# A change to a kernel

A Trainium2 kernel in raw Bass. Each change is traced through the code before it is run; then its result is given, and at the end why.

## The inputs

From the reference program:

~~~python
kernel_name = 'mk_sandwich_d1_jaxref_r4_050e3d'
_drawn_inputs = setup_inputs
def setup_inputs(seed: int=0):
    np.random.seed(seed)
    _w = jnp.asarray
    def _L0_attn_setup():
        import jax, jax.numpy as jnp
        import numpy as np
        H = 1024
        D = H // 4
        key = jax.random.key(seed)
        k1, k2, k3, k4, k5 = jax.random.split(key, 5)
        x = jax.random.normal(k1, (4, 1024, H), dtype=jnp.float32)
        s_in = 1.0 / np.sqrt(H)
        Wqkv = jax.random.normal(k2, (H, 3 * D), dtype=jnp.float32) * s_in
        bqkv = jax.random.normal(k3, (3 * D,), dtype=jnp.float32) * 0.01
        Wo = jax.random.normal(k4, (D, H), dtype=jnp.float32) * (1.0 / np.sqrt(D))
        bo = jax.random.normal(k5, (H,), dtype=jnp.float32) * 0.01
        return {'x': x, 'Wqkv': Wqkv, 'bqkv': bqkv, 'Wo': Wo, 'bo': bo}
    _L0_attn_in = _L0_attn_setup()
    def _L0_ffn_setup():
        import jax, jax.numpy as jnp
        import numpy as np
        D = 1024
        F = 2752
        B, S = (4, 512)
        key = jax.random.key(seed)
        k_x, k_g, k_u, k_d = jax.random.split(key, 4)
        scale = 0.02
        return {'x': jax.random.normal(k_x, (B, S, D), dtype=jnp.float32), 'W_gate': jax.random.normal(k_g, (F, D), dtype=jnp.float32) * scale, 'W_up': jax.random.normal(k_u, (F, D), dtype=jnp.float32) * scale, 'W_down': jax.random.normal(k_d, (D, F), dtype=jnp.float32) * scale}
    _L0_ffn_in = _L0_ffn_setup()
    _d = {'L0_attn_x': _L0_attn_in['x'], 'L0_attn_Wqkv': _L0_attn_in['Wqkv'], 'L0_attn_bqkv': _L0_attn_in['bqkv'], 'L0_attn_Wo': _L0_attn_in['Wo'], 'L0_attn_bo': _L0_attn_in['bo'], 'L0_ffn_W_gate': _L0_ffn_in['W_gate'], 'L0_ffn_W_up': _L0_ffn_in['W_up'], 'L0_ffn_W_down': _L0_ffn_in['W_down']}
    _x0 = _d['L0_attn_x']
    _d['L0_attn_x'] = jax.random.normal(jax.random.fold_in(jax.random.key(seed), 1), (1, 2048, 1024), dtype=_x0.dtype)
    del _x0
    return _d
def setup_inputs(seed=0):
    import zlib
    import numpy as np
    out = dict(_drawn_inputs(seed))
    spreads = {}
    factors = {}
    for name, (base, spread) in spreads.items():
        noise = np.random.default_rng([zlib.crc32(name.encode()), seed]).standard_normal(out[name].shape)
        drawn = base * np.exp(spread * noise) if base else spread * noise
        out[name] = jnp.asarray(drawn.astype(out[name].dtype))
    for name, factor in factors.items():
        out[name] = (out[name] * factor).astype(out[name].dtype)
    return out
~~~

## The kernel

This version passes the check below. Parts that the changes do not touch are left out, as marked.

~~~python
import concourse.bass as bass
from concourse import mybir
F32 = mybir.dt.float32
F32R = mybir.dt.float32r
ACT = mybir.ActivationFunctionType
ALU = mybir.AluOpType
AX = mybir.AxisListType
P = 128
S = 2048
C = 1024
D = 256
F = 2752
EPS = 1e-5
BANK = 512
KC = C // P
KD = D // P
WT = 3 * KD
TILES = S // P
BLOCK = 512
TPB = BLOCK // P
BLOCKS = S // BLOCK
FULL = F // P
REST = F - FULL * P
HALF = C // BANK
# ... lines 25 to 30 left out
KH = KC // 2
PASSES = 2
# ... lines 33 to 40 left out
LNT = TILES - TPB
A11, A12, A22, S1, S2, S3, S4 = range(7)
# ... lines 43 to 47 left out
T_OF = {1: TT3, 2: TT2, 3: TT1, 5: TT4}
Q_OF = {0: Q11, 4: Q21, 6: Q22}
DT_PLACE = (0, 2, 3, 1)
# ... lines 51 to 82 left out
def step_alloc(P_, s, x=0):
# ... lines 84 to 109 left out
SQ = 32
WGT = KP + 1 - EARLY
SUMS = 2 * TPB + 3
# ... lines 113 to 115 left out
def transformer_block(nc, x, xt, wqkv, bqk, bv, wo, bo, wffn, out):
    KB = 1024
    base = -(-nc.sbuf_base // 64) * 64
    def at(name, kb, shape, dt=F32):
        return nc.alloc_sbuf_tensor_at(name, [P] + shape, dt, offset=base + int(kb * KB))
# ... lines 121 to 123 left out
    xn_t = at("xn_t", 80, [2, KC, BLOCK], F32R)
    rows_first = at("rows_first", 0, [TPB, C])
    x_tile = at("x_tile", 16, [TPB, C])
    wqkv_raw = at("wqkv_raw", 48, [WT, KC, P])
    xt_f32 = at("xt_f32", 112, [KC, BLOCK])
# ... lines 129 to 133 left out
    wqk = at("wqk", 156, [2, KC, 2 * D], F32R)
    wv = at("wv", 188, [KC, 2, D], F32R)
# ... lines 136 to 147 left out
    xc = [at(f"xc{i}", 16 * i, [2, KH, BLOCK], F32R) for i in range(7)]
    xc_raw = [at(f"xc_raw{i}", 16 * i + 8, [KH, BLOCK]) for i in range(7)]
    last_w = at("last_w", 0, [2 * KP, 2, BLOCK], F32R)
    last_res = at("last_res", 88, [TPB, C])
    y_all = at("y_all", 112, [4, TPB, BANK])
# ... lines 153 to 157 left out
    gs = at("gs", 118, [4, BLOCK])
    hs = at("hs", 128, [8, BLOCK])
# ... lines 160 to 166 stand in the diff
    w_raw = at("w_raw", 160, [RING, BLOCK])
    slots = at("slots", 176, [SLOTS, 2, BLOCK], F32R)
# ... lines 169 to 184 left out
    neg_mean = tiny("neg_mean", [TPB])
    row_sum = tiny("row_sum", [1])
# ... lines 187 to 194 stand in the diff
    hsp_dram = nc.dram_tensor("hsp_dram", [PASSES, PRODS, KP, P, BLOCK], F32)
    stats_dram = nc.dram_tensor("stats_dram", [BLOCKS, 2, BLOCK], F32)
    sem = nc.alloc_semaphore
    class Norm:
        def __init__(self, name, places):
            self.places = places
            self.stats = tiny(name + "_stats", [places, 2, 6])
            self.moments = tiny(name + "_moments", [2, places])
            self.var_eps = tiny(name + "_var_eps", [places])
            self.rstd = tiny(name + "_rstd", [places])
# ... lines 205 to 209 left out
    norm_a = Norm("norm_a", 1)
    norm_l = Norm("norm_l", 1)
# ... lines 212 to 217 left out
    x_half_loaded = [sem(f"x_half_loaded{h}") for h in range(HALF)]
# ... lines 219 to 232 left out
    a_ready, a_copied, a_normed = sem("a_ready"), sem("a_copied"), sem("a_normed")
    x_res_loaded, x1_ready = sem("x_res_loaded"), sem("x1_ready")
# ... lines 235 to 241 stand in the diff
    s1_done, s2_done, s3_done, s4_done = sem("s1_done"), sem("s2_done"), sem("s3_done"), sem("s4_done")
    xc_high, a11_low, xc_low = sem("xc_high"), sem("a11_low"), sem("xc_low")
# ... lines 244 to 254 left out
    res_loaded = [sem(f"res_loaded{i}") for i in range(TPB)]
    last_res_loaded = sem("last_res_loaded")
    yn_done, y_summed, out_stored = sem("yn_done"), sem("y_summed"), sem("out_stored")
    def cols(i, width=P):
        return bass.ds(i * width, width) if type(i) is not int else slice(i * width, (i + 1) * width)
# ... lines 260 to 263 left out
    def source(n):
        P_, key = ORDER[n]
# ... lines 266 to 270 left out
        if j in T_OF:
            return tt[:, T_OF[j], :]
        return w_raw[:, 4 * pair_buffer(p) + Q_OF[j], :]
    def operand(n, part):
        if resident(ORDER[n]):
            return last_w[:, 2 * (ORDER[n][1][1] - (PRODS - 1) * KP) + ORDER[n][1][2], part, :]
        return slots[:, RING_OF[n] % SLOTS, part, :]
    def piece(tile, h, part=None):
# ... lines 279 to 284 stand in the diff
    def wait_xc_high(engine, P_, slot, h):
        engine.wait_ge(xc_high, 14 * P_ + 2 * XC_HIGH_ORDER.index(slot) + h + 1)
    def wait_xc_low(engine, P_, slot):
        if slot == A11:
            engine.wait_ge(a11_low, 2 * P_ + 2)
        else:
            engine.wait_ge(xc_low, 12 * P_ + 2 * XC_LOW_ORDER.index(slot) + 2)
    def wd_of(k):
        return wd_first[:] if k < EARLY else w_raw[:, 4 * (k % 2):4 * (k % 2) + 4, :]
    def x1_of(t):
        return x1n[:, t - (TILES - 2), :] if t >= TILES - 2 else x1_tile[t % 2][:]
# ... lines 296 to 305 left out
    with nc.Block() as block:
        @block.sync
        def _(sp):
            for h in range(HALF):
# ... lines 310 to 312 left out
            def load_rows(b, dst, loaded):
                rows = x[b * BLOCK:(b + 1) * BLOCK, :].rearrange("(p i) c -> p i c", i=TPB)
                sp.dma_start(dst[:], rows).then_inc(loaded, 16)
            def load_wqkv(m):
                sp.dma_start(wqkv_raw[:, m, :, :], wqkv[m]).then_inc(wqkv_loaded[m], 16)
            def store_stats(b):
                sp.wait_ge(norm_x.rstd_done, b * TPB + TPB)
                for part, stat in ((0, norm_x.moments[:, 0, :]), (1, norm_x.rstd[:, :])):
                    sp.dma_start(stats_dram[b, part, :].rearrange("(p i) -> p i", i=TPB),
                                 stat).then_inc(stats_stored, 16)
            def block_normed(b):
                sp.wait_ge(xt_normed, b * KC)
# ... lines 325 to 327 left out
            def load_transposed(b, h):
                k = cols(h, KC // 2)
# ... lines 330 to 336 left out
            def load_wd(k):
                for h in range(HALF):
# ... lines 339 to 362 left out
            for b in range(2, BLOCKS):
                if b == BLOCKS - 1:
# ... lines 365 to 370 left out
                if b < BLOCKS - 1:
# ... lines 372 to 376 left out
            block_normed(BLOCKS - 1)
# ... lines 378 to 386 left out
            def store_x1(t):
# ... lines 388 to 390 left out
                sp.dma_start(x1_dram[t * P:(t + 1) * P, :], x1_of(t)).then_inc(x1_stored, 16)
# ... lines 392 to 402 left out
                                 pair_quarters(p, h)).then_inc(w_loaded[buffer], 16)
# ... lines 404 to 409 stand in the diff
            def store_cols(b):
                sp.wait_ge(cols_ready, TPB * b + TPB)
                if b > 0:
# ... lines 413 to 442 stand in the diff
            load_residual(1)
            store_wdt(EARLY)
# ... lines 445 to 453 stand in the diff
                k = EARLY + t - 1
# ... lines 455 to 466 left out
                if t == TILES - 1:
                    sp.wait_ge(pt_ready, 4 * TILES)
                    sp.dma_start(x_last[:], x[(TILES - 2) * P:TILES * P, :].rearrange(
                        "(i p) c -> p i c", i=2)).then_inc(x_res_loaded, 16)
# ... lines 471 to 482 stand in the diff
                if t == WGT + 2:
# ... lines 484 to 486 left out
            sp.wait_ge(wgt_stored, 48)
            load_pair(1)
# ... lines 489 to 495 stand in the diff
                    sp.dma_start(hsp_dram[P_, :, k, :, :].rearrange("s p n -> p s n"),
# ... lines 497 to 504 left out
            def load_operand(n):
# ... lines 506 to 508 left out
                elif n == FIRST_DOWN[0]:
                    sp.wait_ge(w_low, pair_last(0, PAIRS - 2, range(PRODS)) + 1)
                elif n == FIRST_DOWN[0] + RING // 2:
                    sp.wait_ge(w_low, pair_last(0, PAIRS - 1, range(PRODS)) + 1)
                if key[0] == "r":
                    r = key[1]
                    part = wrt_dram[:, :] if r == 3 else wffn[0, :, r % 2 * BLOCK:(r % 2 + 1) * BLOCK]
                elif key[0] == "d":
                    i, k = key[1] // KP, key[1] % KP
                    kind, q = D_WEIGHT[i]
                    if key[2] == 0:
                        part = hsp_dram[P_, i, k, :, :]
                    elif kind == "q":
                        part = down_quarters(k, q // 2)[:, q % 2, :]
                    else:
                        part = wdt_dram[DT_PLACE[q], k, :, :]
                else:
                    p, j = key
                    if j in T_OF:
                        part = wgt_dram[T_OF[j], p, :, :]
                    else:
                        part = pair_quarters(p, Q_OF[j] // 2)[:, Q_OF[j] % 2, :]
# ... lines 531 to 551 stand in the diff
                    load_pair(p + 2)
                if p == 0:
                    store_x1(TILES - 2)
                    store_x1(TILES - 1)
                elif p + 1 < PAIRS:
                    store_sums(p + 1)
                i = late_tile(p, LATE_STORE)
                if i is not None:
                    for g in range(2):
                        store_late(i, g, res[:, 1, cols(g, BLOCK)].rearrange("p (k t) -> p k t", k=KH))
                i = late_tile(p, LATE_LOAD)
                if i is not None:
                    if i == 0:
                        sp.wait_ge(x1_stored, 16 * TILES)
                    sp.wait_ge(xq_stored, 32 * (LNT + i))
# ... lines 567 to 577 left out
            for n in range(FIRST_DOWN[0] + 10, ALLOCS):
                P_, key = ORDER[n]
                after = ORDER[n - lead] if n - lead >= FIRST_DOWN[0] else (0, None)
                if P_ == 0:
# ... lines 582 to 587 left out
                    if key == ("d", 20, 0):
                        sp.wait_ge(xq_stored, 32 * TILES)
# ... lines 590 to 593 left out
                    if key == ("d", 24, 0):
                        load_xc(1, A22, 1, 1)
                    if key == ("d", 26, 0):
                        load_xc(1, S2, 1, 0)
                    if key == ("d", 28, 0):
                        load_xc(1, S3, 0, 0)
                    if key == ("d", 30, 0):
                        load_xc(1, S4, 0, 1)
                    if key == ("d", 40, 0):
                        sp.wait_ge(wgt_stored, 16 * (PAIRS + 1))
                        for i in range(TPB):
                            load_res(0, 0, i, i)
                if P_ == 1:
# ... lines 607 to 632 left out
                    if key == ("d", 20, 0):
                        sp.wait_ge(slot_used, used(1, (MIXED, 6)))
                        sp.dma_start(last_res[:], x1_dram[S - BLOCK:S, :].rearrange(
# ... lines 636 to 642 left out
            for i in range(TPB):
                for h in range(HALF):
# ... lines 645 to 651 stand in the diff
            pool.memset(minus_half[:], -0.5)
            pool.memset(eps[:], EPS).then_inc(scalars_set, 1)
# ... lines 654 to 657 left out
            def rstd(norm, n, i):
                pool.wait_ge(norm.moments_done, n + 1)
                pool.tensor_tensor(norm.var_eps[:, i:i + 1], norm.moments[:, 1, i:i + 1], eps[:],
                                   ALU.add).then_inc(norm.eps_added, 1)
                pool.wait_ge(norm.eps_added, n + 1)
                pool.tensor_tensor(norm.rstd[:, i:i + 1], norm.var_eps[:, i:i + 1], minus_half[:],
                                   ALU.pow).then_inc(norm.rstd_done, 1)
            def sum_x1(t):
                pool.wait_ge(x_res_loaded, x_res_count(t))
                pool.wait_ge(a_normed, t + 1)
                pool.tensor_tensor(x1_of(t), x1_of(t), x_res_of(t), ALU.add).then_inc(x1_ready, 1)
            for n in range(2 * TPB):
                rstd(norm_x, n, n % TPB)
# ... lines 671 to 684 left out
            for b in range(1, BLOCKS - 1):
                for i in range(TPB):
                    rstd(norm_x, b * TPB + (TPB + i), i)
                pool.wait_ge(xt_low, (b + 1) * 2 * TPB)
                down_sums(b - 1)
            pool.wait_ge(xt_normed, (BLOCKS - 1) * KC)
# ... lines 691 to 696 left out
            def pair_sums(p, buffer=None, between=None):
# ... lines 698 to 703 left out
                if n > 0:
                    pool.wait_ge(wgt_stored, 16 * (n + (n > 1)))
# ... lines 706 to 708 left out
                if between is not None:
                    rstd(norm_a, between, 0)
                last_sum(p, raw, n)
            def three_sums(raw, n):
                pool.tensor_tensor(tt[:, TT1, :], w_raw[:, raw + Q12, :], w_raw[:, raw + Q11, :],
                                   ALU.subtract).then_inc(t_ready, 1)
                pool.tensor_tensor(tt[:, TT3, :], w_raw[:, raw + Q22, :], w_raw[:, raw + Q12, :],
                                   ALU.subtract).then_inc(t_ready, 1)
                pool.wait_ge(t_ready, 4 * n + 1)
                pool.tensor_tensor(tt[:, TT2, :], w_raw[:, raw + Q22, :], tt[:, TT1, :],
                                   ALU.subtract).then_inc(t_ready, 1)
            def last_sum(p, raw, n):
                if p > 1:
                    pool.wait_ge(w_low, pair_alloc(0, p - 1, 5) + 1)
                pool.wait_ge(t_ready, 4 * n + 3)
# ... lines 724 to 734 stand in the diff
                pool.tensor_tensor(a12, a12, a11, ALU.subtract).then_inc(xs_done, 1)
            def pool_low(n):
                pool.wait_ge(w_high, n + 1)
                pool.tensor_tensor(operand(n, LOW), source(n), operand(n, HIGH).bitcast(F32),
# ... lines 739 to 744 stand in the diff
                    rstd(norm_l, t - 3, 0)
                    pool.wait_ge(x1n_done, t - 2)
                if t > 2 and EARLY + t - 1 < KP:
                    down_sums(EARLY + t - 1)
                if t == WGT + 1:
                    pair_sums(1, pair_buffer(0))
# ... lines 751 to 771 stand in the diff
            def clear_rest(P_):
                if P_ == 0:
                    pool.wait_ge(slot_used, used(0, ("r", 1)))
                pool.memset(h_rest[0:REST, :, :], 0.0).then_inc(rest_cleared, 1)
            def hidden_sums(P_, k):
                n = 4 * KP * P_ + 4 * k
                if k < KP - 1:
                    a12, a22 = hs[:, HA12, :], hs[:, HA22, :]
                    pool.wait_ge(c11_done, P_ * (PAIRS // 2) + k + 1)
                    pool.wait_ge(h_done, h_count(P_, 2 * k + 1, 2))
                else:
                    a12, a22 = h_rest[:, 0, :], h_rest[:, 1, :]
# ... lines 784 to 787 left out
                pool.tensor_tensor(hs[:, HS1, :], hs[:, HA21, :], a22, ALU.add).then_inc(s_done, 1)
                pool.wait_ge(s_done, n + 1)
                pool.tensor_tensor(hs[:, HS2, :], a22, hs[:, HS3, :], ALU.subtract).then_inc(s_done, 1)
# ... lines 791 to 793 left out
                pool.tensor_tensor(hs[:, HS4, :], a12, hs[:, HS2, :], ALU.subtract).then_inc(s_done, 1)
            def sum_y(P_, T, i):
                n = 8 * P_ + 4 * T + i
                pool.wait_ge(yn_done, n + 1)
                if P_ == 1 and T == 1:
                    pool.wait_ge(last_res_loaded, 16)
                    rows = last_res[:, i, :]
                else:
                    place = (1, 2, 3, 1)[i] if T else i
                    count = (16, 32, 32, 32)[place] if P_ == 0 and T else 16
                    if P_ == 0 and T and i == 3:
# ... lines 805 to 811 stand in the diff
            def rstd_y(P_, T, i):
                rstd(norm_y, 8 * P_ + 4 * T + i, i)
            def out_block(P_, T):
                rstd_y(P_, T, 0)
                for i in range(1, TPB):
                    rstd_y(P_, T, i)
# ... lines 818 to 823 stand in the diff
            sum_x1(TILES - 1)
            for p in range(PAIRS):
# ... lines 826 to 829 left out
                if late_tile(p, LATE_STATS) is not None:
                    rstd(norm_l, LNT + late_tile(p, LATE_STATS), 0)
# ... lines 832 to 846 left out
        @block.scalar
        def _(act):
# ... lines 849 to 888 left out
            with act.Fori(0, BLOCKS - 1) as b:
                qk_out(b)
                act.wait_ge(xt_normed, b * KC + KC // 2)
                for i in range(TPB):
                    xt_piece(b * TPB + i, i, 0)
                    if i == 0:
                        act.wait_ge(xt_normed, b * KC + KC)
# ... lines 896 to 901 left out
            qk_out(BLOCKS - 1)
            def q_split(t):
                if type(t) is not int or t > 0:
                    act.wait_ge(s_ready, t * 4)
                else:
                    act.wait_ge(q_copied, KD * BLOCKS)
# ... lines 908 to 924 left out
            def evict_late(i, g):
                act.wait_ge(xq_ready, 2 * i + g + 1)
                act.copy(res[:, 1, cols(g, BLOCK)].rearrange("p (k t) -> p k t", k=KH),
                         ps[:, late_bank(g), :].rearrange("p (k t) -> p k t", k=KH)).then_inc(xq_evicted, 1)
            def high(n):
# ... lines 930 to 938 left out
                elif key[0] == "r":
# ... lines 940 to 942 left out
                        act.wait_ge(rest_t_ready, 1)
                else:
# ... lines 945 to 952 stand in the diff
            def next_high(n):
                high_from[0] = max(high_from[0], n)
# ... lines 955 to 959 left out
            def split_high(P_, slot):
                for h in range(2):
                    split_high_half(P_, slot, h)
            def split_high_half(P_, slot, h):
# ... lines 964 to 970 stand in the diff
            def attend(t):
# ... lines 972 to 978 left out
                if t == TILES - 1:
                    act.wait_ge(xs_stored, 64 * TPB)
                    act.wait_ge(xq_stored, 32 * LNT)
# ... lines 982 to 986 left out
            first = (BLOCKS - 1) * TPB
# ... lines 988 to 1004 left out
            split_high(0, A22)
# ... lines 1006 to 1011 left out
            def copy_m1(P_, p):
                gp = P_ * PAIRS + p
                act.wait_ge(slot_used, used(P_, (p, 0)))
                if gp == 0:
                    act.wait_ge(xq_stored, 32 * LNT)
# ... lines 1017 to 1023 stand in the diff
                    act.wait_ge(c11_done, P_ * (PAIRS // 2) + p // 2)
# ... lines 1025 to 1031 left out
            def gates(P_):
                for key in gate_order(P_):
# ... lines 1034 to 1036 left out
                    if p == "r":
# ... lines 1038 to 1042 left out
                        if P_ == 0 and j < 3:
                            split_high(0, (S1, S3, S4)[j])
# ... lines 1045 to 1056 left out
                    if early and j == 0:
                        split_high(0, S2)
# ... lines 1059 to 1062 left out
                    if P_ == 0 and j == 5:
                        for g, stage in enumerate((LATE_NORM, LATE_MORE)):
                            if late_tile(p, stage) is not None:
                                evict_late(late_tile(p, stage), g)
            def copy_out(P_, i, k):
# ... lines 1068 to 1073 left out
                act.copy(y_all[:, dst, k, :], ps[:, (4, 0, 4)[i - 1] + k, :]).then_inc(d_copied, 1)
            def downs(P_):
                for i in range(PRODS if P_ == 0 else PRODS - 1):
                    for k in range(KP):
# ... lines 1078 to 1080 left out
                        if P_ == 0:
                            if i == 1 and 5 <= k < 11:
                                split_high_half(1, (A11, A12, A22)[(k - 5) // 2], (k + 1) % 2)
                            if i == 2 and k in (7, 8):
                                split_high_half(1, S1, (k + 1) % 2)
                            if i == 3 and 5 <= k < 9:
                                split_high_half(1, (S3, S2)[(k - 5) // 2], (k + 1) % 2)
                            if i == 4 and k in (7, 8):
                                split_high_half(1, S4, (k + 1) % 2)
            gates(0)
            downs(0)
            for i in range(TPB):
                act.wait_ge(slot_used, used_step(0, STEPS - 1))
                act.copy(y_all[:, YC21, i, :], ps[:, 4 + i, :]).then_inc(c21_copied, 1)
            gates(1)
            downs(1)
            for i in range(TPB):
                act.wait_ge(mean_negated, i + 1)
                for h in range(HALF):
# ... lines 1100 to 1103 left out
        def _(dve):
# ... lines 1105 to 1109 left out
            def moments(norm, i):
                dve.bn_aggr(norm.moments[:, :, i], norm.stats[:, i, :, :]).then_inc(norm.moments_done, 1)
# ... lines 1112 to 1133 left out
            def scale(b, k):
                dve.wait_ge(xt_centred, b * KC + (k + 1 - KC))
# ... lines 1136 to 1158 left out
            def project(b, more):
# ... lines 1160 to 1171 left out
                for k in range(1, KC):
                    centre(b + 1, k)
                for k in range(KC):
# ... lines 1175 to 1182 left out
            for h in range(HALF):
# ... lines 1184 to 1186 left out
            moments(norm_x, 0)
            def x_moments(i):
                x_stats(i)
                stats_in(norm_x, i)
                moments(norm_x, i)
# ... lines 1192 to 1208 left out
            for i in range(TPB):
# ... lines 1210 to 1213 left out
                moments(norm_x, i)
            split_wqk(3)
            dve.wait_ge(bqkv_loaded, 32)
            with dve.Fori(0, BLOCKS - 2) as b:
                project(b, True)
            project(BLOCKS - 2, False)
            dve.wait_ge(wo_high, 1)
            low(wo_sb[:, LOW, :, :], wo_raw[:], wo_sb[:, HIGH, :, :]).then_inc(wo_low, 1)
            k_split(BLOCKS - 1)
# ... lines 1223 to 1243 left out
            def pt_split(t, g, bank):
                dve.wait_ge(pt_high, t * 4 + (g + 1))
                k = slice(4 * g, 4 * g + 4)
                low(probs_t[:, LOW, k, :], ps[:, bank, :].rearrange("p (k t) -> p k t", k=4),
# ... lines 1248 to 1254 stand in the diff
            def a_stats(t):
                dve.wait_ge(a_copied, t * 2 + 2)
                if t > 0:
                    dve.wait_ge(norm_a.moments_done, t)
                row_stats(norm_a, 0, x1_of(t))
                stats_in(norm_a, t)
# ... lines 1261 to 1264 left out
            def a_norm(t):
                normed(norm_a, t, 0, x1_of(t), a_normed)
            def a_moments(t):
                if t > 0:
                    dve.wait_ge(a_normed, t)
                moments(norm_a, 0)
# ... lines 1271 to 1282 left out
            def split_low(P_, slot):
                for h in range(2):
                    split_low_half(P_, slot, h)
            def split_low_half(P_, slot, h):
                wait_xc_high(dve, P_, slot, h)
                if P_ == 1 and slot in (A22, S3):
                    dve.wait_ge(s2_done, h + 1)
                if P_ == 1 and slot == S2:
                    dve.wait_ge(s4_done, h + 1)
                low(piece(xc[slot], h, LOW), piece(xc_raw[slot], h),
# ... lines 1293 to 1300 stand in the diff
                dve.wait_ge(s1_done, h + 1)
                dve.wait_ge(s3_done, h + 1)
                dve.tensor_tensor(piece(xc_raw[S2], h), piece(xc_raw[A22], h), piece(xc_raw[S3], h),
                                  ALU.subtract).then_inc(s2_done, 1)
            def x1_norm(t, g):
                u = t - 3
                if g == 1:
                    dve.wait_ge(x1_ready, u + 1)
                    row_stats(norm_l, 0, x1_of(u))
                if g == 2:
# ... lines 1311 to 1327 stand in the diff
                    ot_split(t - 2)
# ... lines 1329 to 1351 left out
            first = (BLOCKS - 1) * TPB
# ... lines 1353 to 1377 left out
            def rest_mult(P_, b):
                dve.wait_ge(rest_silued, 2 * P_ + b + 1)
                rows = slice(REST, P)
                dve.tensor_tensor(h_rest[rows, b, :], h_rest[rows, b, :], ps[rows, 2 + b, :],
# ... lines 1382 to 1390 left out
            def post(P_, p, j):
# ... lines 1392 to 1402 left out
                if j == 3:
                    if is_up(p):
# ... lines 1405 to 1411 stand in the diff
                    dve.wait_ge(u3_done, gp + 1)
# ... lines 1413 to 1440 left out
            def late_norm(p, j):
                i = late_tile(p, LATE_STATS)
                if i is not None and j == 0:
                    dve.wait_ge(late_loaded, 16 * i + 16)
                    row_stats(norm_l, 0, res[:, 1, :])
                if i is not None and j == 1:
                    stats_in(norm_l, LNT + i)
                    moments(norm_l, 0)
                i = late_tile(p, LATE_NORM)
                if i is not None and j == 0:
                    normed(norm_l, LNT + i, 0, res[:, 1, :], x1n_done)
# ... lines 1452 to 1464 left out
            def gates(P_):
                for place, key in enumerate(gate_order(P_)):
                    n = ALLOC[P_, key]
                    p, j = key
                    if P_ == 1:
                        if place < 2 * TPB:
                            (y_stats, y_moments)[place % 2](0, 1, place // 2)
                        if place % 2 and 3 <= place < 2 * TPB + 3:
                            y_norm(0, 1, (place - 3) // 2)
                    if p == "r":
# ... lines 1475 to 1478 left out
                        if P_ == 0 and j < 3:
                            split_low(0, (S1, A22, S2)[j])
# ... lines 1481 to 1484 left out
                    if P_ == 0 and p == 0:
                        if j == 4:
                            split_low(0, S3)
# ... lines 1488 to 1511 left out
            def y_norm(P_, T, i):
                dve.wait_ge(norm_y.rstd_done, 8 * P_ + 4 * T + i + 1)
# ... lines 1514 to 1583 left out
        def _(pe):
# ... lines 1585 to 1694 left out
            pe.wait_ge(k_low, KD * BLOCKS)
# ... lines 1696 to 1704 left out
            def rest(P_, r):
                n = ALLOC[P_, ("r", r)]
                slot = (A11, A12, S1, A22)[r]
                pe.wait_ge(w_low, n + 1)
                wait_xc_low(pe, P_, slot)
# ... lines 1710 to 1726 left out
            pe.wait_ge(a_copied, HALF * (last_tile - 1))
            project_output(0)
            project_output(1)
            def product(P_, p, j):
# ... lines 1731 to 1740 left out
                if p == 1 and j == 0:
                    if P_ == 0:
                        pe.wait_ge(a_copied, HALF * TILES)
# ... lines 1744 to 1772 left out
            def transpose_late(i, g):
                p = 4 * i + LATE_NORM + g
                if g == 0:
                    pe.wait_ge(x1n_done, LNT + i + 1)
                pe.wait_ge(u2_done, p + 1)
                transposes(4 * (p % 2) + 1, KH * g, res[:, 1, :], KH).then_inc(xq_ready, 1)
            def gates(P_):
                for p, j in gate_order(P_):
# ... lines 1781 to 1786 left out
                    if P_ == 0 and p == 0 and j == 0:
                        pe.wait_ge(ot_low, TILES)
                        pe.wait_ge(a_copied, HALF * last_tile)
# ... lines 1790 to 1829 left out
def kernel(**inputs):
# ... lines 1831 to 1845 left out
    for h in range(HALF):
        part = down[:, h * BANK:(h + 1) * BANK]
# ... lines 1848 to 1871 left out
~~~

## The check

Each version is built for the chip and then run in the instruction-level simulator with its race detector on. The run must end, and the outputs must be finite and agree with the reference within bounds. A version can fail by a data race, a semaphore race, a deadlock, NaN or inf, wrong values, a read of memory that it has not written, or a refusal by the build. The simulator fills memory that was never written with NaN and refuses most reads of bytes that still belong to an earlier tile.

## Change 1, to the kernel above

~~~diff
--- before.py
+++ after.py
@@ -160,7 +160,7 @@
     x1n = at("x1n", 128, [2, C])
     res = at("res", 144, [TPB, C])
     h_rest = at("h_rest", 144, [2, BLOCK])
-    x_cols = at("x_cols", 176, [KC, P // SQ, TPB, SQ])
+    x_cols = at("x_cols", 176, [2, P // SQ, KH, TPB, SQ])
     first_a1 = at("first_a1", 148, [2, KH, P])
     first_a2 = at("first_a2", 200, [2, KH, P])
     tt = at("tt", 152, [4, BLOCK])
@@ -187,8 +187,8 @@
     inv_sum = tiny("inv_sum", [1])
     ps = nc.alloc_psum_tensor("ps", [P, 8, BANK], F32)
     x1_dram = nc.dram_tensor("x1_dram", [S, C], F32)
-    xq_dram = nc.dram_tensor("xq_dram", [PASSES, 2, 2, P, KH, BLOCK], F32)
-    xs_dram = nc.dram_tensor("xs_dram", [4, P, KH, BLOCK], F32)
+    xq_dram = nc.dram_tensor("xq_dram", [PASSES, 2, 2, P, TPB, KH, P], F32)
+    xs_dram = nc.dram_tensor("xs_dram", [4, P, TPB, KH, P], F32)
     wdt_dram = nc.dram_tensor("wdt_dram", [4, KP, P, BLOCK], F32)
     wgt_dram = nc.dram_tensor("wgt_dram", [4, PAIRS, P, BLOCK], F32)
     wrt_dram = nc.dram_tensor("wrt_dram", [P, BLOCK], F32)
@@ -235,7 +235,8 @@
     x1_stored, x1n_done = sem("x1_stored"), sem("x1n_done")
     cols_ready = sem("cols_ready")
     xq_ready, xq_evicted, xq_stored = sem("xq_ready"), sem("xq_evicted"), sem("xq_stored")
-    xp_loaded, xs_done, xs_stored, t1_loaded = sem("xp_loaded"), sem("xs_done"), sem("xs_stored"), sem("t1_loaded")
+    xp_loaded = [sem("xp_loaded0"), sem("xp_loaded1")]
+    xs_done, xs_stored, t01_loaded = sem("xs_done"), sem("xs_stored"), sem("t01_loaded")
     wdt_ready, wdt_stored = sem("wdt_ready"), sem("wdt_stored")
     wgt_stored = sem("wgt_stored")
     xc_loaded = [sem(f"xc_loaded{i}") for i in range(7)]
@@ -279,6 +280,10 @@
         if part is None:
             return tile[:, 2 * h:2 * h + 2, :]
         return tile[:, part, 2 * h:2 * h + 2, :]
+    def first_part(i, n):
+        if i % 2:
+            return tt[:, n, :].rearrange("p (k t) -> p k t", k=KH)
+        return (first_a1, first_a2)[n // 2][:, n % 2, :, :]
     XC_HIGH_ORDER = (A11, A12, A22, S1, S3, S2, S4)
     XC_LOW_ORDER = (A12, S1, A22, S3, S2, S4)
     POOL_LOWS = 4
@@ -404,6 +409,8 @@
             def store_sums(p):
                 sp.wait_ge(t_ready, 4 * sum_rank(p) + 4)
                 sp.dma_start(wgt_dram[:, p, :, :].rearrange("q p n -> p q n"), tt[:]).then_inc(wgt_stored, 16)
+            def load_sums(p):
+                sp.dma_start(tt[:], wgt_dram[:, p, :, :].rearrange("q p n -> p q n")).then_inc(t01_loaded, 16)
             def store_rest_sum():
                 sp.wait_ge(rest_t_ready, 1)
                 sp.dma_start(wrt_dram[:, :], w_raw[:, Q12, :]).then_inc(wgt_stored, 16)
@@ -413,30 +420,35 @@
                     sp.wait_ge(xq_stored, 128 * b)
                 for g in range(2):
                     for a in range(P // SQ):
-                        sp.dma_start(xq_dram[b // 2, b % 2, g, :, :, cols(a)].rearrange(
-                                         "(b j) k n -> j k b n", j=SQ),
-                                     x_cols[a * SQ:(a + 1) * SQ, KH * g:KH * g + KH, :, :, :].rearrange(
-                                         "j k b u i -> j k b (u i)")).then_inc(xq_stored, 16)
+                        sp.dma_start(xq_dram[b // 2, b % 2, g, :, a, :, :].rearrange("(b j) k n -> j b (k n)", j=SQ),
+                                     x_cols[a * SQ:(a + 1) * SQ, g, :, :, :, :].rearrange(
+                                         "j b k u i -> j b (k u i)")).then_inc(xq_stored, 16)
             def store_late(i, g, tile):
                 sp.wait_ge(xq_evicted, 2 * i + g + 1)
                 if g == 0:
                     sp.wait_ge(xq_stored, 32 * (LNT + i))
-                sp.dma_start(xq_dram[1, 1, g, :, :, cols(i)], tile).then_inc(xq_stored, 16)
+                sp.dma_start(xq_dram[1, 1, g, :, i, :, :], tile).then_inc(xq_stored, 16)
+            def load_columns(slot, part):
+                for k in range(KH):
+                    sp.dma_start(xc_raw[slot][:, k, :].rearrange("p (a n) -> p a n", a=TPB),
+                                 part[:, :, k, :]).then_inc(xc_loaded[slot], 16)
             def load_xc(P_, slot, block, g):
-                sp.dma_start(xc_raw[slot][:], xq_dram[P_, block, g]).then_inc(xc_loaded[slot], 16)
+                load_columns(slot, xq_dram[P_, block, g])
             def load_first_sum(slot):
-                sp.dma_start(xc_raw[slot][:], xs_dram[(S1, S2, S3, S4).index(slot)]).then_inc(xc_loaded[slot], 16)
+                load_columns(slot, xs_dram[(S1, S2, S3, S4).index(slot)])
             def load_first(i):
-                sp.wait_ge(xq_stored, 256)
-                if i > 0:
-                    sp.wait_ge(xs_stored, 64 * i)
-                for block, tile in enumerate((first_a1, first_a2)):
-                    for g in range(2):
-                        sp.dma_start(tile[:, g, :, :], xq_dram[0, block, g, :, :, cols(i)]).then_inc(xp_loaded, 16)
+                if i == 0:
+                    sp.wait_ge(xq_stored, 256)
+                elif i == 1:
+                    sp.wait_ge(wgt_stored, 48)
+                else:
+                    sp.wait_ge(xs_stored, 64 * (i - 1))
+                for n in range(4):
+                    sp.dma_start(first_part(i, n), xq_dram[0, n // 2, n % 2, :, i, :, :]).then_inc(xp_loaded[i % 2], 16)
             def store_first_sums(i):
                 sp.wait_ge(xs_done, 4 * i + 4)
-                for j, part in enumerate((first_a2[:, 1], first_a1[:, 0], first_a2[:, 0], first_a1[:, 1])):
-                    sp.dma_start(xs_dram[j, :, :, cols(i)], part).then_inc(xs_stored, 16)
+                for j, n in enumerate((3, 0, 2, 1)):
+                    sp.dma_start(xs_dram[j, :, i, :, :], first_part(i, n)).then_inc(xs_stored, 16)
             load_residual(0)
             load_wd(EARLY)
             load_wd(EARLY + 1)
@@ -445,9 +457,14 @@
             for t in range(2, TILES):
                 if SUMS <= t < SUMS + TPB:
                     load_first(t - SUMS)
+                if t >= 6 and t % TPB == 2:
+                    store_cols(t // TPB - 1)
+                if SUMS < t < SUMS + TPB:
+                    store_first_sums(t - SUMS - 1)
                 if t == TILES - 1:
                     sp.wait_ge(q_low, TILES)
                     load_xc(0, A11, 0, 0)
+                    store_first_sums(TPB - 1)
                     sp.wait_ge(s_ready, 4 * TILES)
                     load_xc(0, A12, 0, 1)
                     load_xc(0, A22, 1, 1)
@@ -471,12 +488,9 @@
                     sp.wait_ge(xs_stored, 64 * TPB)
                     sp.wait_ge(pv_ready, TILES)
                     load_first_sum(S1)
+                    load_sums(0)
                     load_first_sum(S3)
                     load_first_sum(S2)
-                if t >= 6 and t % TPB == 2:
-                    store_cols(t // TPB - 1)
-                if SUMS <= t < SUMS + TPB:
-                    store_first_sums(t - SUMS)
                 store_x1(t - 2)
                 if t < TILES - 2:
                     load_residual(t)
@@ -489,7 +503,7 @@
             sp.wait_ge(a_copied, HALF * TILES)
             load_first_sum(S4)
             sp.wait_ge(w_low, pair_last(0, 0, T_OF) + 1)
-            sp.dma_start(tt[:], wgt_dram[:, 1, :, :].rearrange("q p n -> p q n")).then_inc(t1_loaded, 16)
+            load_sums(1)
             def spill(P_, k):
                 sp.wait_ge(s_done, 4 * KP * P_ + 4 * k + 4)
                 if k < KP - 1:
@@ -531,21 +545,19 @@
                 sp.dma_start(w_raw[:, tile_of(n), :], part).then_inc(tile_loaded[tile_of(n)], 16)
             def row_block(block, i):
                 return slice(block * BLOCK + i * P, block * BLOCK + (i + 1) * P)
-            def column_rows(dram, block, i):
-                rows = dram[block * BLOCK:(block + 1) * BLOCK, :]
-                if block == BLOCKS - 1:
-                    return rows[i * P:(i + 1) * P, :]
-                return rows.rearrange("(u a j) c -> a u j c", u=TPB, j=SQ)[i]
+            def column_rows(block, i, u):
+                return slice(block * BLOCK + u * P + i * SQ, block * BLOCK + u * P + (i + 1) * SQ)
             def load_late(i):
                 sp.dma_start(res[:, 1, :], x1_dram[row_block(BLOCKS - 1, i), :]).then_inc(late_loaded, 16)
             def load_res(P_, T, i, place):
-                sp.dma_start(res[:, place, :], column_rows(x1_dram, 2 * P_ + T, i)).then_inc(res_loaded[place], 16)
+                for u in range(TPB):
+                    sp.dma_start(res[u * SQ:(u + 1) * SQ, place, :],
+                                 x1_dram[column_rows(2 * P_ + T, i, u), :]).then_inc(res_loaded[place], 16)
             def store_out(P_, T, i):
                 sp.wait_ge(y_summed, 8 * P_ + 4 * T + i + 1)
-                rows = column_rows(out, 2 * P_ + T, i)
-                sp.dma_start(rows.rearrange("p (h n) -> p h n" if 2 * P_ + T == BLOCKS - 1
-                                            else "u j (h n) -> u j h n", h=HALF),
-                             y_all[:, 2 * T:2 * T + 2, i, :]).then_inc(out_stored, 16)
+                for u in range(TPB):
+                    sp.dma_start(out[column_rows(2 * P_ + T, i, u), :].rearrange("p (h n) -> p h n", h=HALF),
+                                 y_all[u * SQ:(u + 1) * SQ, 2 * T:2 * T + 2, i, :]).then_inc(out_stored, 16)
             for p in range(PAIRS):
                 if p + 2 < PAIRS:
                     sp.wait_ge(w_low, pair_last(0, p, range(PRODS)) + 1)
@@ -645,7 +657,7 @@
                     sp.wait_ge(y_summed, 8 + TPB + 2 * i + h + 1)
                     sp.dma_start(out[row_block(BLOCKS - 1, i), cols(h, BANK)],
                                  y_all[:, YC21 + h, i, :]).then_inc(out_stored, 16)
-            sp.wait_ge(out_stored, 16 * (TILES + TPB))
+            sp.wait_ge(out_stored, 64 * LNT + 16 * HALF * TPB)
         @block.gpsimd
         def _(pool):
             pool.memset(ident[:], 0.0).then_inc(ident_cleared, 1)
@@ -724,11 +736,13 @@
                 pool.tensor_tensor(tt[:, TT4, :], w_raw[:, raw + Q21, :], tt[:, TT2, :],
                                    ALU.subtract).then_inc(t_ready, 1)
             def first_sums(i):
-                a11, a12, a21, a22 = first_a1[:, 0], first_a1[:, 1], first_a2[:, 0], first_a2[:, 1]
-                pool.wait_ge(xp_loaded, 64 * i + 64)
+                a11, a21, a22 = first_part(i, 0), first_part(i, 2), first_part(i, 3)
+                pool.wait_ge(xp_loaded[i % 2], 64 * (i // 2) + 64)
                 pool.tensor_tensor(a22, a21, a22, ALU.add).then_inc(xs_done, 1)
                 pool.wait_ge(xs_done, 4 * i + 1)
                 pool.tensor_tensor(a21, a11, a21, ALU.subtract).then_inc(xs_done, 1)
+            def more_first_sums(i):
+                a11, a12, a22 = first_part(i, 0), first_part(i, 1), first_part(i, 3)
                 pool.wait_ge(xs_done, 4 * i + 2)
                 pool.tensor_tensor(a11, a22, a11, ALU.subtract).then_inc(xs_done, 1)
                 pool.wait_ge(xs_done, 4 * i + 3)
@@ -739,6 +753,7 @@
                                    ALU.subtract).then_inc(w_low, 1)
             def attend(t):
                 if t == TILES - 1:
+                    more_first_sums(TPB - 1)
                     for n in range(POOL_LOWS):
                         pool_low(n)
                 if 3 <= t < TILES - 1:
@@ -751,21 +766,23 @@
                 if t == WGT + 2:
                     pair_sums(0)
                     rest_sum()
+                if SUMS < t < SUMS + TPB:
+                    more_first_sums(t - SUMS - 1)
+                rstd(norm_a, t - 2, 0)
+                sum_x1(t - 2)
                 if SUMS <= t < SUMS + TPB:
                     first_sums(t - SUMS)
-                rstd(norm_a, t - 2, 0)
-                sum_x1(t - 2)
             for t in range(2, TILES):
                 attend(t)
             def sum_s3(h):
                 if h == 0:
-                    pool.wait_ge(xc_loaded[S3], 32)
-                    pool.wait_ge(xc_loaded[S2], 32)
+                    pool.wait_ge(xc_loaded[S3], 128)
+                    pool.wait_ge(xc_loaded[S2], 128)
                 pool.tensor_tensor(piece(xc_raw[S3], h), piece(xc_raw[S3], h), piece(xc_raw[S2], h),
                                    ALU.subtract).then_inc(s3_done, 1)
             def sum_s4(h):
                 if h == 0:
-                    pool.wait_ge(xc_loaded[S4], 32)
+                    pool.wait_ge(xc_loaded[S4], 128)
                 pool.wait_ge(s2_done, h + 1)
                 pool.tensor_tensor(piece(xc_raw[S4], h), piece(xc_raw[S4], h), piece(xc_raw[S2], h),
                                    ALU.subtract).then_inc(s4_done, 1)
@@ -805,7 +822,7 @@
                         count = 48
                     if P_ == 1:
                         count = (32, 64, 48, 48)[place]
-                    pool.wait_ge(res_loaded[place], count)
+                    pool.wait_ge(res_loaded[place], TPB * count)
                     rows = res[:, place, :]
                 y = y_all[:, 2 * T:2 * T + 2, i, :]
                 pool.tensor_tensor(y, y, rows.rearrange("p (h n) -> p h n", h=HALF), ALU.add).then_inc(y_summed, 1)
@@ -818,6 +835,7 @@
                     sum_y(P_, T, i - 1)
                 sum_y(P_, T, TPB - 1)
             clear_rest(0)
+            pool.wait_ge(xs_stored, 64 * TPB)
             pair_sums(2, between=TILES - 2)
             sum_x1(TILES - 2)
             rstd(norm_a, TILES - 1, 0)
@@ -945,8 +963,8 @@
                     p, j = key
                     if j in Q_OF:
                         act.wait_ge(w_loaded[pair_buffer(p)], pair_loads(p))
-                    elif p == 1:
-                        act.wait_ge(t1_loaded, 16)
+                    elif p < 2:
+                        act.wait_ge(t01_loaded, 16 * p + 16)
                     else:
                         act.wait_ge(t_ready, 4 * sum_rank(p) + {3: 1, 1: 2, 2: 3, 5: 4}[j])
                 act.copy(operand(n, HIGH), source(n)).then_inc(w_high, 1)
@@ -964,7 +982,7 @@
                 if P_ == 1 and slot in (S1, S2, S3, S4):
                     act.wait_ge((s1_done, s2_done, s3_done, s4_done)[(S1, S2, S3, S4).index(slot)], h + 1)
                 elif h == 0:
-                    act.wait_ge(xc_loaded[slot], 16 * P_ + 16)
+                    act.wait_ge(xc_loaded[slot], 64 * P_ + 64)
                 if P_ == 0 and slot == S4 and h == 0:
                     act.wait_ge(x1_stored, 16 * (TILES - 2))
                 act.copy(piece(xc[slot], h, HIGH), piece(xc_raw[slot], h)).then_inc(xc_high, 1)
@@ -1017,7 +1035,7 @@
                 if gp > 1:
                     act.wait_ge(u2_done, gp - 1)
                 if P_ == 1 and p == 0:
-                    act.wait_ge(out_stored, 16 * TPB)
+                    act.wait_ge(out_stored, 64 * TPB)
                 act.copy(e1_of(P_, p)[:], ps[:, 4 * (p % 2), :]).then_inc(e1_done, 1)
             def silu_c11(P_, p):
                 if p >= 2:
@@ -1248,7 +1266,7 @@
                     probs_t[:, HIGH, k, :]).then_inc(pt_low, 1)
             def a_out(t, h):
                 if t >= TILES - 2:
-                    dve.wait_ge(cols_ready, LNT - 2 + t - (TILES - 2) + 1)
+                    dve.wait_ge(cols_ready, LNT)
                 dve.wait_ge(a_ready, t * 2 + (h + 1))
                 dve.tensor_tensor(x1_of(t)[:, cols(h, BANK)], ps[:, 4 + h, :], bo_sb[:, cols(h, BANK)],
                                   ALU.add).then_inc(a_copied, 1)
@@ -1293,8 +1311,8 @@
                     piece(xc[slot], h, HIGH)).then_inc(a11_low if slot == A11 else xc_low, 1)
             def sum_s1(h):
                 if h == 0:
-                    dve.wait_ge(xc_loaded[S2], 32)
-                    dve.wait_ge(xc_loaded[A22], 32)
+                    dve.wait_ge(xc_loaded[S2], 128)
+                    dve.wait_ge(xc_loaded[A22], 128)
                 dve.tensor_tensor(piece(xc_raw[S1], h), piece(xc_raw[S2], h), piece(xc_raw[A22], h),
                                   ALU.add).then_inc(s1_done, 1)
             def sum_s2(h):
@@ -1311,17 +1329,18 @@
                     stats_in(norm_l, u)
                     moments(norm_l, 0)
                 if g == 3:
-                    if u > 1:
-                        dve.wait_ge(cols_ready, u - 1)
+                    if u > 0:
+                        dve.wait_ge(cols_ready, u)
                     dve.wait_ge(norm_l.rstd_done, u + 1)
-                    dve.tensor_scalar(x1n[:, u % 2, :], x1_of(u), norm_l.moments[:, 0, 0:1], norm_l.rstd[:, 0:1],
+                    dve.tensor_scalar(x1n[:, 0, :], x1_of(u), norm_l.moments[:, 0, 0:1], norm_l.rstd[:, 0:1],
                                       ALU.subtract, ALU.mult).then_inc(x1n_done, 1)
             def x1_blocks(u):
                 dve.wait_ge(x1n_done, u + 1)
                 if u >= TPB and u % TPB == 0:
                     dve.wait_ge(xq_stored, 32 * u)
-                dve.transpose(x_cols[:, :, :, u % TPB, :].rearrange("p k b i -> p (k b) i"),
-                              x1n[:, u % 2, :].rearrange("p (m i) -> p m i", i=SQ)).then_inc(cols_ready, 1)
+                dve.transpose(x_cols[:, :, :, :, u % TPB, :].rearrange("p g b k i -> p g k b i"),
+                              x1n[:, 0, :].rearrange("p (g k b i) -> p g k b i", g=2, k=KH, i=SQ)
+                              ).then_inc(cols_ready, 1)
             def attend(t):
                 invert_sum(t - 1)
                 if t >= 2:
@@ -1405,7 +1424,7 @@
                         if P_ or p > 1:
                             dve.wait_ge(hsp_stored, 16 * ((KP + 2) * P_ + pair_k(p)))
                         if P_ == 1 and p == 1:
-                            dve.wait_ge(out_stored, 16 * 2 * TPB)
+                            dve.wait_ge(out_stored, 64 * 2 * TPB)
                         if P_ == 0 and p == 1:
                             dve.wait_ge(x1_stored, 16 * TILES)
                     dve.wait_ge(slot_used, used(P_, (p, 3)))
~~~

### Trace

1. Hunks in order.
- `x_cols` becomes `[2, 4, KH, TPB, 32]`; `xq_dram` and `xs_dram` become `[.., P, TPB, KH, P]`.
- `xp_loaded` splits in two; `t1_loaded` becomes `t01_loaded`.
- `first_part` puts odd pieces in `tt`. `load_sums` is new.
- `store_cols`, `store_late`, `load_xc`, `load_first_sum`, `load_first` and `store_first_sums` are recut, and `load_columns` is new.
- The SP loop is reordered, and `load_sums(0)` is added at t=15.
- Residual loads and output stores become four DMAs each, and their counts are multiplied by 4.
- The pool splits `first_sums`, moves it after `sum_x1`, and gains a wait on `xs_stored`.
- ACT waits on `t01_loaded`, 64-sized `xc_loaded` counts and `out_stored`.
- DVE's `x1_norm` and `x1_blocks` use only `x1n[:, 0, :]`, and the `a_out` wait and the transpose pattern change.

2. Space. The old `x_cols` has 8·4·4·32 = 4096 floats and the new one has 2·4·4·4·32 = 4096. It stays 16 KiB, at 176..192. `tt` (152..160) holds four 2 KiB pieces, and each `first_part(odd, n)` is `[P, 4, 128]`, exactly one of them. Nothing grows.

3. Layout. The 32x32 block transpose puts input row 32a+i, column 32m+j at partition 32a+j, block m, place i. The input reads m as (g k b), and the output view is `"p g b k i -> p g k b i"`, so the blocks match. `store_cols` sends partition j, block b to DRAM partition 32b+j, place a, (k, u·32+i). That is row 128u+32a+i of column 512g+128k+32b+j. `load_columns` puts (a, n) at column 128a+n of chunk k, the old arrangement. Both DMA sides have shape [32, 4, 512]. The SBUF partition remains dim 0.

4. Is the transpose operand legal? Its output now has four free dims with element steps 2048, 128, 512 and 1. Steps 128 and 512 stand in crossed order, so they do not merge. The Trainium skill's SBUF page describes an operand as a start address with a 4-D layout and a separate channel count. Four free dims fit that layout. Whether the transpose builder takes all four is not stated, so some risk stays.

5. Rows out. `column_rows(block, i, u)` gives rows 512·block+128u+32i, 32 of them, against partitions 32u..32u+31. Column 128i+32u+j in step 3 is row 128u+32i+j, so they agree for i=0, 2 and 3. Residual loads use the same map. Late block 3 is stored at place i in natural order, and its final stores use `row_block`.

6. Counts. One `load_columns` adds 64. ACT waits 64 in pass 0 and 128 in pass 1, and the sums wait 128. `load_res` adds 64, the same as `TPB*16`. Output stores give 12·64 + 8·16 = 896, and the last wait is 64·12 + 16·2·4 = 896. The mid-kernel waits 64·4 and 64·8 match blocks 0 and 1.

7. First sums, the four trips.
- i=0 at SP t=11 waits for `xq_stored` 256. `store_cols(0)` at t=6 and `store_cols(1)` at t=10 give 8·16 each, 256 in all.
- i=1 at t=12 waits for `wgt_stored` 48, then loads `tt`.
- i=2 at t=13 waits for `xs_stored` 64. Only piece 0's four stores, from t=12, have been issued, so 64 is exact.
- i=3 at t=14 waits for 128, with pieces 0 and 1 issued.
- `xp_loaded[0]` serves i=0 (64) and i=2 (128), and the second load is issued only after piece 0 was stored. `xp_loaded[1]` behaves likewise. No foreign increments can meet a wait.

8. Could `load_first(1)` wait for a store issued behind it? The third weight-sum store appears to be under `if t == WGT + 2`, later in the iteration. WGT = KP+1-EARLY, and KP is 11. If EARLY is 3, that store belongs to t=11, ahead of t=12. If EARLY were 2, it would be in t=12 and SP would hang. EARLY is not printed. The pool does `down_sums(0)` and `down_sums(1)` inside its block loop and has further lines after the last block, which favours 3. This is not proof of a hang.

9. Pool against SP at t=12. Piece 0 gets two sums at pool t=11. At t=12 `more_first_sums(0)` runs before the wait for piece 1, so `store_first_sums(0)` can proceed. At t=15 `more_first_sums(TPB - 1)` comes first, and SP's `store_first_sums(3)` needs only that plus `q_low`. Operand roles are kept: n = 3, 0, 2, 1 are the old S1, S2, S3, S4 parts. The chain waits 4i+1, 4i+2 and 4i+3 remain.

10. `tt` handover. `load_sums(0)` follows `sp.wait_ge(xs_stored, 64 * TPB)`, so odd piece 3 has left `tt`. It reads DRAM that the 48 wait in `load_first(1)` covered. `load_sums(1)` follows pair 0's last T low, which implies the first 16 of `t01_loaded` arrived, so 32 is unambiguous. `pair_sums(2)` gains its own `xs_stored` wait.

11. Does `load_sums(0)` come too late? It follows `pv_ready` 16, while pool t=15 performs `pool_low(0..3)` before `rstd(norm_a, 13)`. If one of these four were a T operand, a cycle would threaten. The visible order clues are `used(0, ("r", 1))` early, S1 and A22 lows at r0 and r1, S3 at pair 0's j=4, and S2 at r2. They suggest r0, r1, (0,0), (0,4), which use only A11, A12 and raw weights. `ORDER` and ACT's tail are left out, so no cycle is shown.

12. Single-buffered `x1n`. Norm u waits for `cols_ready` u, so transpose u-1 must precede it in DVE order. The call place is left out. Since `store_cols` at t=6 needs u=3, a call in the same or the next iteration is plausible. The last tiles write `x1n` halves after `cols_ready` 12 = LNT, which covers tile 11's read.

13. `store_cols` now sits ahead of the weight section. At t=6 it needs `cols_ready` 4. The pool's x1n_done 5 at t=7 implies that count, through DVE's new wait for u=4. A weight load held back for the pool's t=7 use is therefore released. For t=10 the placing of pair 1's load is unseen.

14. Weighing. Layout, counts, parity buffers and the `tt` handover all close. The riskiest new access is loading piece 1 into `tt`, closed by `sp.wait_ge(wgt_stored, 48)`. What remains are hang risks in unseen order (steps 8, 11 and 12) and the 4-dim transpose. The forecast is a pass.

Verdict before the run: it passes the check (chance of passing: 70 in 100).

### Result

The version passed the check. It also gave the right result on a Trainium2 chip.

## Why change 1 passed

A near version failed with a semaphore race:

~~~text
SemaphoreRace: SP (I-331) increments semaphore 188:xp_loaded from 64 to 80 and is not ordered after Pool (I-1984)'s wait for it >= 64, which can be met by SP (I-321) (incremented it to 16), SP (I-322) (incremented it to 32), SP (I-323) (incremented it to 48), SP (I-324) (incremented it to 64) and also by SP (I-322) (incremented it to 32), SP (I-323) (incremented it to 48), SP (I-324) (incremented it to 64) and this update: on hardware the wait may pass after either.
~~~

From that version to this one (the hunks that bear on the fault; one other is left out):

~~~diff
--- before.py
+++ after.py
@@ -236,5 +236,6 @@
     cols_ready = sem("cols_ready")
     xq_ready, xq_evicted, xq_stored = sem("xq_ready"), sem("xq_evicted"), sem("xq_stored")
-    xp_loaded, xs_done, xs_stored, t1_loaded = sem("xp_loaded"), sem("xs_done"), sem("xs_stored"), sem("t1_loaded")
+    xp_loaded = [sem("xp_loaded0"), sem("xp_loaded1")]
+    xs_done, xs_stored, t01_loaded = sem("xs_done"), sem("xs_stored"), sem("t01_loaded")
     wdt_ready, wdt_stored = sem("wdt_ready"), sem("wdt_stored")
     wgt_stored = sem("wgt_stored")
@@ -409,4 +410,6 @@
                 sp.wait_ge(t_ready, 4 * sum_rank(p) + 4)
                 sp.dma_start(wgt_dram[:, p, :, :].rearrange("q p n -> p q n"), tt[:]).then_inc(wgt_stored, 16)
+            def load_sums(p):
+                sp.dma_start(tt[:], wgt_dram[:, p, :, :].rearrange("q p n -> p q n")).then_inc(t01_loaded, 16)
             def store_rest_sum():
                 sp.wait_ge(rest_t_ready, 1)
@@ -442,5 +445,5 @@
                     sp.wait_ge(xs_stored, 64 * (i - 1))
                 for n in range(4):
-                    sp.dma_start(first_part(i, n), xq_dram[0, n // 2, n % 2, :, i, :, :]).then_inc(xp_loaded, 16)
+                    sp.dma_start(first_part(i, n), xq_dram[0, n // 2, n % 2, :, i, :, :]).then_inc(xp_loaded[i % 2], 16)
             def store_first_sums(i):
                 sp.wait_ge(xs_done, 4 * i + 4)
@@ -486,4 +489,5 @@
                     sp.wait_ge(pv_ready, TILES)
                     load_first_sum(S1)
+                    load_sums(0)
                     load_first_sum(S3)
                     load_first_sum(S2)
@@ -734,5 +738,5 @@
             def first_sums(i):
                 a11, a21, a22 = first_part(i, 0), first_part(i, 2), first_part(i, 3)
-                pool.wait_ge(xp_loaded, 64 * i + 64)
+                pool.wait_ge(xp_loaded[i % 2], 64 * (i // 2) + 64)
                 pool.tensor_tensor(a22, a21, a22, ALU.add).then_inc(xs_done, 1)
                 pool.wait_ge(xs_done, 4 * i + 1)
@@ -960,6 +964,6 @@
                     if j in Q_OF:
                         act.wait_ge(w_loaded[pair_buffer(p)], pair_loads(p))
-                    elif p == 1:
-                        act.wait_ge(t1_loaded, 16)
+                    elif p < 2:
+                        act.wait_ge(t01_loaded, 16 * p + 16)
                     else:
                         act.wait_ge(t_ready, 4 * sum_rank(p) + {3: 1, 1: 2, 2: 3, 5: 4}[j])
~~~

The easiest place to break is the counting of first-piece loads, because piece 1 may load while Pool is still on piece 0. `load_first(1)` waits only for `wgt_stored` 48, which orders it neither after Pool's wait for piece 0 nor after the increments which that wait counts. In the near version every piece incremented one `xp_loaded`. Pool's wait for 64 could then be met by three of piece 0's increments plus the one that the message gives as "from 64 to 80". That rule comes from the message. The Trainium skill's DMA page agrees: two DMAs in flight on one semaphore can fill each other's count.

Here `.then_inc(xp_loaded[i % 2], 16)` separates the parities, and Pool waits for `64 * (i // 2) + 64`. Piece 2 returns to `xp_loaded[0]` only after `xs_stored` 64. That needs piece 0's stores, then `xs_done` 4, then Pool's earlier wait. Piece 3 follows `xs_stored` 128 and piece 1 in the same way.

The near version also put odd pieces in `tt` but lacked `load_sums(0)`, while ACT waited only on `t_ready` for pair 0. It would likely have read the wrong sums; the run stopped at the race and does not show this. The passing version reloads them and waits for `t01_loaded` 16. Pair 1's load follows pair 0's T lows, so it cannot meet the wait for 16, and the wait for 32 needs both loads.

The trace in hindsight. Step 7 decided it: it gave the parity semaphores' counts (64 and 128), the `xs_stored` waits of 64 and 128, and the order that keeps a second load behind the first piece's stores. Step 10 closed the `tt` reload. Step 5 lists only i=0, 2 and 3, while the same row formula also agrees for i=1. Steps 8, 11, 12 and 13 leaned partly on left-out lines: the value of EARLY, the first four entries of ORDER, the place of the transpose call and the load of pair 1. Step 10 did not show from printed lines how `pair_sums(2)` is kept behind the two reloads of `tt`. The pass settles that no hang arises from those orders and that the build takes the transpose with four free dims. The separate chip run gave the right result.

To carry over. When a load is moved ahead so that two pieces are in flight, check that its semaphore increments are ordered after the consumer's wait for the previous piece, or after the increments which that wait counts. If they are ordered after neither, check for one semaphore per buffer and that each reuse follows the earlier wait or the increments it counted.
